# A change to a kernel

A Trainium2 kernel in raw Bass. Each change is traced through the code before it is run; then its result is given, and at the end why.

## The inputs

From the reference program:

~~~python
kernel_name = 'mk_seq_postln_d1_jaxref_r4_95c1f3'
~~~

The reference program's inputs, by name, type and shape:

~~~text
L0_attn_x: float32 [8, 1024, 256]
L0_attn_w_q: float32 [256, 256]
L0_attn_s_q: float32 []
L0_attn_b_q: float32 [256]
L0_attn_w_k: float32 [256, 256]
L0_attn_s_k: float32 []
L0_attn_b_k: float32 [256]
L0_attn_w_v: float32 [256, 256]
L0_attn_s_v: float32 []
L0_attn_b_v: float32 [256]
L0_attn_w_o: float32 [256, 256]
L0_attn_s_o: float32 []
L0_attn_b_o: float32 [256]
L0_ffn_w_gate: float32 [704, 256]
L0_ffn_w_up: float32 [704, 256]
L0_ffn_w_down: float32 [256, 704]
~~~

## The kernel

This version passes the check below. Parts that the changes do not touch are left out, as marked.

~~~python
import itertools
import math
from contextlib import ExitStack
from dataclasses import dataclass
from typing import Callable
import concourse.bass as bass
from concourse import mybir
F32 = mybir.dt.float32
F32R = mybir.dt.float32r
BF16 = mybir.dt.bfloat16
ALU = mybir.AluOpType
ACT = mybir.ActivationFunctionType
AX = mybir.AxisListType
P = 128
BANK = 512
NB, S, H = 8, 1024, 256
T = NB * S
NH, D = 16, 16
I = 704
BLK = 16
HC = H // P
GH = 4
NG = NH // GH
AV = 32
GP = GH // 2
HALF = P // 2
PARTS_Q = (0, 0, 1)
PARTS_K = (0, 1, 0)
SLOTS = len(PARTS_Q)
DV = D + 1
NTILES = T // P
KR = SLOTS * D
KM = KR + 2
SCORE_ORDER = (1, 3, 0, 2)
ALONE_ORDER = (1, 0, 3, 2)
RING = 3
PR = 3
# ... lines 38 to 43 stand in the diff
AHEAD = 6
LEAD = 2 * AHEAD
BQ = 32
ARRIVED = 16 * 2 * (P // BQ)
# ... lines 48 to 64 left out
class At:
    def __init__(self, r, k, unroll):
        self.r, self.k, self.u = r, k, unroll
    def plus(self, d):
        return At(self.r, self.k + d, self.u)
    def lin(self, a, c=0):
        return a * self.k + c if self.r is None else self.r * (a * self.u) + (a * self.k + c)
    def slot(self, n):
        return self.k % n
    def turn(self, n, a, c=0):
        if self.r is None:
            return a * (self.k // n) + c
        return self.r * (a * (self.u // n)) + (a * (self.k // n) + c)
    def ok(self, n):
        return self.r is not None or 0 <= self.k < n
# ... lines 80 to 88 left out
def wait(eng, sem, n):
    if isinstance(n, int):
        if n > 0:
            eng.wait_ge(sem, n)
    else:
        assert n.min_val > 0
        eng.wait_ge(sem, n)
class Chain:
    def __init__(self, eng, sem, per_step, i):
        self.eng, self.sem, self.n, self.per, self.i = eng, sem, 0, per_step, i
# ... lines 99 to 106 left out
def max_column(u):
    half, pair, t = max_tile_at(u)
    return (half * GP + pair) * (S // P) + t
class MaximaOut:
    def __init__(self, turned_rows, mrow, turned, parted, arrived):
        self.turned_rows, self.mrow, self.turned, self.parted, self.arrived = turned_rows, mrow, turned, parted, arrived
    def turn(self, nc, dve, negmax, i):
        wait(dve, self.parted, i.lin(2))
        nc.vector.transpose(self.turned_rows[:, :], negmax[:, i.slot(RING)]).then_inc(self.turned, 1)
    def part(self, nc, pool, i):
        pool.wait_ge(self.turned, i.lin(1, 1))
        wait(pool, self.arrived, i.lin(ARRIVED))
# ... lines 119 to 122 left out
    def into_stack(self, sp, qs, i):
        sp.wait_ge(self.parted, i.lin(2, 2))
        for part in range(2):
            rows = qs[KR + part:P:HALF, i.slot(RING)].bitcast(F32).rearrange("a j (t b q) -> a (j t) b q", b=P // BQ,
                                                                             q=BQ)
            for b in range(P // BQ):
                sp.dma_start(rows[:, :, b, :], self.mrow[b * BQ:(b + 1) * BQ, part].bitcast(F32)
                             ).then_inc(self.arrived, 16)
def build(nc, x, w_q, s_q, b_q, w_k, s_k, b_k, w_v, s_v, b_v, w_o, s_o, b_o, w_gate, w_up, w_down, out):
    x_tok = x.rearrange("b s h -> (b s) h")
    out_tok = out.rearrange("b s h -> (b s) h")
# ... lines 134 to 139 stand in the diff
        local = lambda inner: lambda name, shape, dt=F32: inner.enter_context(nc.sbuf_tensor(name, shape, dt))
        ps = ctx.enter_context(nc.psum_tensor("ps", [P, 8, BANK], F32))
        ident = sb("ident", [P, P])
        wT = sb("wT", [P, 2, HC, H])
        s_all = sb("s_all", [P, 4])
        b_col = sb("b_col", [P, 2, HC])
        b_row = sb("b_row", [P, 2, H])
        amax_w = sb("amax_w", [P, 3, 8 * H // BLK])
        rcp_w = sb("rcp_w", [P, 3, 8 * H // BLK])
        numbers = sb("numbers", [P, 4])
        qs = sb("qs", [P, RING, GP, S], F32R)
        ks = sb("ks", [P, RING, GP, S], F32R)
# ... lines 152 to 155 left out
        craw = sb("craw", [P, QH, BANK])
        sums = sb("sums", [GH * SB, QH, BANK // SB])
        maxima_out = MaximaOut(turned_rows, mrow, sem("mrow_turned"), sem("mrow_parted"), sem("mrow_in"))
        qk_stored = [sem(f"qk_stored{j}") for j in range(2)]
        craw_ready = sem("craw_ready")
# ... lines 161 to 168 stand in the diff
        ffn_w_in = [sem(f"ffn_w_in{j}") for j in range(3)]
        qk_float = sem("qk_float")
        v_ready = sem("v_ready")
        wt_psum = sem("wt_psum")
        wt_ready = sem("wt_ready")
        wt_split = sem("wt_split")
        scales_done = sem("scales_done")
        with ExitStack() as inner:
            sbi = local(inner)
            vals = sbi("vals", [P, NTILES, NH, DV])
            first = project(nc, sbi, sem, x_tok, (w_q, w_k, w_v, w_o), (s_q, s_k, s_v, s_o), (b_q, b_k, b_v, b_o),
# ... lines 180 to 187 stand in the diff
        room = sb("room", [P, PR * GH * BANK])
        fq = sb("fq", [P, 3 * 4 * H])
        wd = sb("wd", [P, HC, I])
# ... lines 191 to 202 stand in the diff
            def _(sp):
                first.sync(sp)
                second.sync(sp)
                third.sync(sp, range(TILES_RUN))
# ... lines 207 to 226 left out
def project(nc, sb, sem, x_tok, ws, ss, bs, ffn_ws, amax_w, rcp_w, scales_done, qk_dram, vals, ps, ident, wT, s_all, b_col, b_row, numbers, weights_in,
            qk_consts_in, vo_consts_in, qs, ks, stack_in, negmax, maxima_out, qk_stored, qk_float, v_ready):
    C = BANK
    NCH = T // C
    TJ = C // P
# ... lines 232 to 235 left out
    MX, QK, VV = 2, 4, 6
# ... lines 237 to 240 left out
    xin = sb("xin", [P, 2, TJ, H])
# ... lines 242 to 255 left out
    x_in = [sem(f"x_in{j}") for j in range(2)]
# ... lines 257 to 274 left out
    def unit_at(u):
        group, n = divmod(u, MU)
# ... lines 277 to 284 left out
        return (At(None, k, 2) for k in range(NCH))
    def load_chunk(eng, i):
        eng.dma_start(xin[:, i.slot(2)], x_tok[bass.ds(i.lin(C), C), :].rearrange("(j p) h -> p j h", p=P)
                      ).then_inc(x_in[i.slot(2)], 16)
    def sync(sp):
# ... lines 290 to 306 left out
        def stage_weights(job):
            if job is None:
                return
            wait(sp, scales_done, 3 * job)
            src = (ffn_ws[2].rearrange("(c p) i -> p c i", p=P) if job == 2
                   else ffn_ws[job].rearrange("(j p) h -> p j h", p=I // 8))
            dst = staged(job).rearrange("p (c i) -> p c i", c=src.shape[1])
            sp.dma_start(dst, src).then_inc(stage_in, 16)
        for i in chunks():
# ... lines 316 to 319 left out
            for m in range(4):
                sp.wait_ge(qk_split, i.lin(4, m + 1))
                half = qk_dram[m // 2].rearrange("t b (c p) n -> b c p t n", p=P)
                half = half[bass.ds(i.turn(2, 1), 1), m % 2, :, :, i.slot(2) * C:(i.slot(2) + 1) * C]
                sp.dma_start(half.rearrange("b p t n -> (b p) t n"),
                             parts[:, i.slot(2), m].bitcast(F32)).then_inc(qk_stored[i.slot(2)], 16)
    def gpsimd(pool):
# ... lines 327 to 334 left out
        for m in range(2, 4):
            pool.dma_start(s_all[:, m:m + 1], ss[m].partition_broadcast(P)).then_inc(vo_consts_in, 16)
            pool.dma_start(b_row[:, m - 2], bs[m].partition_broadcast(P)).then_inc(vo_consts_in, 16)
        pool.wait_ge(ident_ready, 1)
        nc.gpsimd.memset(vals[:, 0:LAST, :, D:DV], 1.0).then_inc(v_ones, 1)
        for n, value in enumerate((EPS, -0.5, 1e-12, FLAT)):
            nc.gpsimd.memset(numbers[:, n:n + 1], value).then_inc(numbers_ready, 1)
        pool.wait_ge(v_ones, 1)
        pool.wait_ge(numbers_ready, 4)
        for half in range(2):
# ... lines 345 to 348 left out
        nc.gpsimd.memset(vals[:, LAST:, :, D:DV], 1.0).then_inc(v_ones, 1)
        maxima_out.part(nc, pool, At(None, 0, RING))
    def tensor(pe):
        def weights_by_input(m):
# ... lines 353 to 355 left out
            for c in range(HC):
                for o in range(HC):
                    last = nc.tensor.transpose(ps[:, w_bank(m), c * H + o * P:c * H + (o + 1) * P],
                                               w_nat[:, m, o, c * P:(c + 1) * P], ident[:, :])
            last.then_inc(wT_psum, 1)
        def transpose_x(i):
            pe.wait_ge(x_in[i.slot(2)], i.turn(2, 16, 16))
            wait(pe, xT_ready, i.lin(1))
            for c in range(HC):
                for j in range(TJ):
                    last = nc.tensor.transpose(ps[:, c, j * P:(j + 1) * P],
                                               xin[:, i.slot(2), j, c * P:(c + 1) * P], ident[:, :])
            last.then_inc(xT_psum, 1)
        def max_unit(i, k):
# ... lines 370 to 372 left out
            group, t, pair, bank = unit_at(u)
            if u % MU == 0:
                pe.wait_ge(stack_in[group], LOADS)
            wait(pe, max_read, u)
            for half in range(2):
                rows = slice(half * HALF, half * HALF + KR)
                last = nc.tensor.matmul(ps[:, MX + half, :], qs[rows, group, pair, t * P:(t + 1) * P],
                                        ks[rows, group, pair, bank * BANK:(bank + 1) * BANK],
                                        start=True, stop=True)
            last.then_inc(max_psum, 1)
        def queries_and_keys(i, m):
            wait(pe, qk_float, i.lin(4, m - 1))
            for n, (a, b) in enumerate(PROJECTED):
# ... lines 386 to 388 left out
                for c in range(HC):
                    last = nc.tensor.matmul(ps[:, QK + m % 2, :], wqk[:, a, m // 2, c, (m % 2) * P:(m % 2 + 1) * P],
                                            x_half[:, i.slot(2), c, :], start=n == 0 and c == 0,
                                            stop=n == len(PROJECTED) - 1 and c == HC - 1)
            last.then_inc(qk_psum, 1)
        def values(i, j):
            if j % 2 == 0:
                wait(pe, v_ready, i.lin(2, j // 2 - 1))
            for c in range(HC):
                last = nc.tensor.matmul(ps[:, VV + j // 2, (j % 2) * H:(j % 2 + 1) * H],
                                        xT[:, i.slot(2), c, j * P:(j + 1) * P], wT[:, 0, c, :],
                                        start=c == 0, stop=c == HC - 1)
            if j % 2 == 1:
                last.then_inc(v_psum, 1)
# ... lines 403 to 439 left out
    def scalar(act):
        def copy_xT(i):
# ... lines 442 to 444 left out
            wait(act, v_psum, i.lin(2, -2))
            nc.scalar.activation(xh[:, i.slot(2)], ps[:, 0:2, :], ACT.Copy).then_inc(xh_ready, 1)
            nc.scalar.activation(xT[:, i.slot(2)], ps[:, 0:2, :], ACT.Copy).then_inc(xT_ready, 1)
        def copy_weights(m):
            act.wait_ge(wT_psum, m + 1)
            dst = wqk[:, 0, m] if m < 2 else wT[:, m - 2]
            nc.scalar.activation(dst, ps[:, w_bank(m), :].rearrange("p (c o) -> p c o", c=HC),
                                 ACT.Copy).then_inc(wT_ready, 1)
        def copy_qk(i, m):
            act.wait_ge(qk_psum, i.lin(4, m + 1))
            wait(act, qk_split, i.lin(4, m - 1))
# ... lines 456 to 465 left out
        for i in chunks():
# ... lines 467 to 470 left out
            wait(act, qk_stored[i.slot(2)], i.turn(2, 64))
# ... lines 472 to 480 left out
    def vector(dve):
        def take_max(i, k):
            u = units(i)[k]
            if u is not None:
                group, t, pair, bank = unit_at(u)
# ... lines 486 to 489 left out
        def whole_max(group, tiles, done):
            whole, first, second = (a.rearrange("p (h t) -> p h t", t=S // P)[:, :, 0:tiles]
                                    for a in (negmax[:, group], halfmax[:, group, 0], halfmax[:, group, 1]))
            dve.wait_ge(max_read, done)
# ... lines 494 to 507 left out
        def weight_scales(job):
# ... lines 509 to 516 left out
            nc.vector.tensor_scalar(amax_w[0:np_, job, 0:nb], amax_w[0:np_, job, 0:nb], 1.0 / 6.0, 1e-12,
                                    ALU.mult, ALU.max).then_inc(scales_done, 1)
            dve.wait_ge(scales_done, 3 * job + 2)
            nc.vector.reciprocal(rcp_w[0:np_, job, 0:nb], amax_w[0:np_, job, 0:nb]).then_inc(scales_done, 1)
        def values(i, n):
            dve.wait_ge(v_psum, i.lin(2, n + 1))
            for j in (2 * n, 2 * n + 1):
                last = nc.vector.scalar_tensor_tensor(
# ... lines 525 to 528 left out
            last.then_inc(v_ready, 1)
# ... lines 530 to 559 left out
def ffn_weight_jobs(wgu, wd):
    np_ = wgu.shape[0]
    return [(wgu[:, 0].rearrange("p j (n e) -> p (j n) e", e=BLK), np_, 8 * H // BLK),
            (wgu[:, 1].rearrange("p j (n e) -> p (j n) e", e=BLK), np_, 8 * H // BLK),
            (wd[:, :, :].rearrange("p c (n e) -> p (c n) e", e=BLK), P, HC * I // BLK)]
def invert_sums(nc, dve, i, sums, craw_stored, rden_ready):
    for qh in range(QH):
        dve.wait_ge(craw_stored[qh], i.lin(32, 32))
    nc.vector.reciprocal(sums[:, :, :], sums[:, :, :]).then_inc(rden_ready, 1)
def store_rden(sp, i, rden_dram, sums, rden_ready, rden_stored):
    sp.wait_ge(rden_ready, i.lin(1, 1))
    n = i.lin(1)
# ... lines 572 to 589 stand in the diff
    part = (PARTS_Q, PARTS_K)[side][j]
    for half in range(2):
        src = groups[part, bass.ds(i.lin(1), 1), half].rearrange("x d j n -> (x d) j n")
        at = half * HALF + j * D
        eng.dma_start(stack[at:at + D, n].bitcast(F32), src).then_inc(stack_in[n], 16)
def load_stacks(eng, i, qk_dram, qs, ks, stack_in):
    for side, stack in enumerate((qs, ks)):
        for j in range(len(PARTS_Q)):
# ... lines 598 to 604 stand in the diff
    SRING = 3
    MX, SC, PV = 0, 4, 7
    WB = I // 8
    FQ_PER_GROUP = 8
    FQ_STEPS = 6 * (2 * len(MIDS) + 5)
    prob = room[:, :].rearrange("p (r h n) -> p r h n", r=PR, h=GH)
    wgu = sb("wgu", [WB, 2, 8, H])
    max_psum = sem("max_psum")
    max_read = sem("max_read")
    score_psum = sem("score_psum")
# ... lines 615 to 620 stand in the diff
        eng.wait_ge(v_ready, 2 * (T // BANK))
    BARE = (NGR - 1) * ST - AHEAD
    BARE_BANKS = (0, 2, 3, 4)
    WT = 5
    PIECES = 2
    FILL_PE = {(NGR - 1) * ST + 2: (1, 0), (NGR - 1) * ST + 3: (1, 1),
               (NGR - 1) * ST + 6: (2, 0), (NGR - 1) * ST + 7: (2, 1)}
    FILL_ACT = {(NGR - 1) * ST + 6: (1, 1), (NGR - 1) * ST + 8: (2, 2), (NGR - 1) * ST + 11: (2, 1)}
    def number(i, s):
        return i.k * ST + s
# ... lines 631 to 648 left out
        return (At(None, k, RING) for k in range(-1, NGR))
    def maxima(i, s):
        if s < ST - AHEAD:
            return i.plus(1), 2 * (s + AHEAD)
        return i.plus(2), 2 * (s - (ST - AHEAD))
    def sync(sp):
        projections_done(sp)
        def store(i, qh):
            sp.wait_ge(craw_ready, i.lin(QH, qh + 1))
            n = i.lin(1)
            sp.dma_start(ctx_dram[bass.ds(n % NG, 1), :, bass.ds((n // NG) * S + qh * BANK, BANK)]
                         .rearrange("a p n -> (a p) n"), craw[:, qh]).then_inc(craw_stored[qh], 16)
            if qh == 0:
# ... lines 662 to 667 stand in the diff
                load_stacks(sp, i.plus(2), qk_dram, qs, ks, stack_in)
            if i.k == 0:
                for j in range(2):
                    sp.dma_start(wgu[:, j], ffn_ws[j].rearrange("(j p) h -> p j h", p=WB)).then_inc(ffn_w_in[j], 16)
# ... lines 672 to 689 stand in the diff
        def max_due(i, u):
            if u == 0:
                pe.wait_ge(stack_in[i.slot(RING)], i.turn(RING, LOADS, LOADS))
            wait(pe, max_read, item[i.k, u] - 1)
        def max_bank(i, u, bank):
            half, pair, t = max_tile_at(u)
            rows = slice(half * HALF, half * HALF + KR)
            return nc.tensor.matmul(ps[:, MX + 2 * (item[i.k, u] % 2) + bank, :],
                                    qs[rows, i.slot(RING), pair, t * P:(t + 1) * P],
                                    ks[rows, i.slot(RING), pair, bank * BANK:(bank + 1) * BANK],
                                    start=True, stop=True)
        def score_tile(i, s, n):
# ... lines 702 to 704 left out
            wait(pe, prob_ready, i.lin(ST * GH, scores_due(i, s, n)))
# ... lines 706 to 710 left out
            qh, kt = divmod(s, KT)
            pair, half = divmod(score_order(i, s)[n], 2)
# ... lines 713 to 717 left out
        def max_and_scores(j, u, ahead, first):
            if j is not None:
                max_due(j, u)
            for bank in range(QH):
                if j is not None:
                    last = max_bank(j, u, bank)
                    if bank == QH - 1:
                        last.then_inc(max_psum, 1)
                if ahead is not None:
                    score_tile(*ahead, first + bank)
        def values(i, s, half):
            qh, kt = divmod(s, KT)
            cols = slice(half * BANK // 2, (half + 1) * BANK // 2)
            if half == 0:
                pe.wait_ge(prob_ready, i.lin(ST * GH, (s + 1) * GH))
                if kt == 0:
                    wait(pe, craw_ready, i.lin(QH, qh))
                if i.k == 0 and s == 0:
                    pe.wait_ge(v_ready, 2 * (T // BANK))
            for h in range(GH):
                last = nc.tensor.matmul(ps[h * AV:h * AV + DV, PV, cols],
# ... lines 739 to 741 left out
            if half == 1:
                last.then_inc(pv_done, 1)
        def weights_across(n):
# ... lines 745 to 750 left out
            if piece == 0:
                wait(pe, wt_split, u)
            for j in range(4 * piece, 4 * piece + 4):
                last = nc.tensor.transpose(ps[:, WT + j // 4, (j % 4) * WB:(j % 4 + 1) * WB],
                                           wgu[:, m, j, c * P:(c + 1) * P], ident[0:WB, 0:WB])
            if piece == PIECES - 1:
                last.then_inc(wt_psum, 1)
# ... lines 758 to 782 left out
        for half in range(2):
            values(At(None, NGR - 1, RING), ST - 1, half)
    def scalar(act):
        def exps(i, s, tiles):
            wait(act, pv_done, i.lin(ST, s - (PR - 1)))
            for n in tiles:
                act.wait_ge(score_psum, i.lin(ST * GH, s * GH + n + 1))
                nc.scalar.activation(prob[:, prob_slot(i, s), score_order(i, s)[n], :],
                                     ps[:, score_bank(i, s, n), :],
                                     ACT.Exp, scale=float(D) ** -0.5).then_inc(prob_ready, 1)
        def copy_values(i, qh):
            act.wait_ge(pv_done, i.lin(ST, (qh + 1) * KT))
            wait(act, craw_stored[qh], i.lin(32))
            nc.scalar.activation(craw[:, qh], ps[:, PV, :], ACT.Copy).then_inc(craw_ready, 1)
        for i in groups():
            for s in range(ST):
                j, t = (i.plus(1), 0) if s == ST - 1 else (i, s + 1)
                before, qh = (i, s // KT - 1) if s else (i.plus(-1), QH - 1)
# ... lines 801 to 812 left out
    def vector(dve):
        def weights_across(u):
            m, c = divmod(u, HC)
            dve.wait_ge(wt_psum, u + 1)
# ... lines 817 to 819 left out
            nc.vector.tensor_copy(high, across).then_inc(wt_ready, 1)
            dve.wait_ge(wt_ready, u + 1)
            nc.vector.tensor_tensor(low, across, high.bitcast(F32), ALU.subtract).then_inc(wt_split, 1)
        for i in groups():
            if i.k < 0:
                continue
            for s in range(ST):
# ... lines 827 to 832 left out
                for u in (first, first + 1):
# ... lines 834 to 839 left out
                    if s == ST - AHEAD and u == 0 and i.ok(NGR - 1):
                        dve.wait_ge(max_read, item[i.k + 1, MU - 1] + 1)
                        maxima_out.turn(nc, dve, negmax, i.plus(1))
        fill.vector(dve, range(FILL))
    def gpsimd(pool):
        n = [0]
        group = [1]
        def link(ins):
            n[0] += 1
            ins.then_inc(fq_chain, 1)
# ... lines 850 to 858 stand in the diff
        for job in range(3):
            pool.wait_ge(ffn_w_in[job], 16)
        for job, half in itertools.product(range(3), range(2)):
            w, np_, nb = ffn_weight_jobs(wgu, wd)[job]
            nb = nb // 2
            blocks = slice(half * nb, (half + 1) * nb)
            w = w[:, blocks]
            norm, mag, tmp = (f[0:np_, 0:nb * BLK].rearrange("p (n e) -> p n e", e=BLK) for f in fq)
            rcp = rcp_w[0:np_, job, blocks].unsqueeze(2).to_broadcast([np_, nb, BLK])
            scale = amax_w[0:np_, job, blocks].unsqueeze(2).to_broadcast([np_, nb, BLK])
            link(nc.gpsimd.tensor_tensor(norm, w, rcp, ALU.mult))
            link(nc.gpsimd.tensor_scalar(w, norm, 0.0, 2.0, ALU.is_gt, ALU.mult))
            link(nc.gpsimd.tensor_tensor(norm, norm, norm, ALU.mult))
            for m, (mid, gain) in enumerate(MIDS):
                dst = mag if m == 0 else tmp
                link(nc.gpsimd.tensor_scalar(dst, norm, mid * mid, gain, ALU.is_gt, ALU.mult))
                if m:
                    link(nc.gpsimd.tensor_tensor(mag, mag, tmp, ALU.add))
            link(nc.gpsimd.tensor_tensor(w, w, mag, ALU.mult))
            link(nc.gpsimd.tensor_tensor(w, w, mag, ALU.subtract))
            link(nc.gpsimd.tensor_tensor(w, w, scale, ALU.mult))
        assert n[0] == FQ_STEPS
        while group[0] < NGR:
            next_maxima()
    return Programs(sync, gpsimd, tensor, scalar, vector)
# ... lines 884 to 891 stand in the diff
    centre = sb("centre", [P, 2, 2])
    bend_of_x = sb("bend_of_x", [P, H])
    bend_of_h = sb("bend_of_h", [P, I])
    xm = sb("xm", [P, H], BF16)
    xqT = sb("xqT", [P, 2, HC, P], F32R)
    blocks = sb("blocks", [P, 2, 3, NBH + NBX])
    hm = sb("hm", [P, 2, I], BF16)
    hg = sb("hg", [P, I])
# ... lines 900 to 915 stand in the diff
            at = taken[0]
            taken[0] = at + math.prod(shape)
            part = room[:, at:taken[0]]
# ... lines 919 to 925 stand in the diff
    x1 = take(U, H)
    xn = take(H)
    xg = take(H)
    xq = take(H)
    take = takes(room)
    sg = take(I)
# ... lines 932 to 938 stand in the diff
    sems = {name: sem(name) for name in names}
    stored = [sem(f"stored{j}") for j in range(2)]
    x_across = ps[:, HT + 1, H:2 * H]
    def due(eng, name, n):
        wait(eng, sems[name], min(n, NT) if isinstance(n, int) else n)
# ... lines 944 to 964 stand in the diff
                sp.dma_start(out_tok[bass.ds(t.lin(P), P), :], fin[:, t.slot(2)]
                             ).then_inc(stored[t.slot(2)], 16)
        for j in range(2):
            sp.wait_ge(stored[j], 16 * (NT // 2))
    def part_of(t, c):
        return slice(0, P) if c < IC - 1 else slice(t.slot(2) * HALF, (t.slot(2) + 1) * HALF)
    def across(t, c):
        if c < IC - 1:
            return slice(0, P), slice(c * P, (c + 1) * P)
# ... lines 974 to 984 stand in the diff
        def gate_and_up(t):
            due(pe, "xqT_ready", t.lin(1, 1))
            due(pe, "h_made", t.lin(1))
            for n0 in range(0, 2 * I, BANK):
                n1 = min(n0 + BANK, 2 * I)
                for n, (a, b) in enumerate(PRODUCTS):
                    for c in range(HC):
                        last = nc.tensor.matmul(ps[:, GU + n0 // BANK, 0:n1 - n0], xqT[:, a, c, :],
                                                wguT[:, b, c, n0:n1], start=n == 0 and c == 0,
                                                stop=n == len(PRODUCTS) - 1 and c == HC - 1)
                if n0 < I <= n1:
                    last.then_inc(sems["gate_psum"], 1)
            last.then_inc(sems["up_psum"], 1)
        def h_by_width(t):
            due(pe, "hq_ready", t.lin(1, 1))
            for c in (4, 5, 0, 1, 2, 3):
                rows, columns = across(t, c)
                last = nc.tensor.transpose(ps[rows, HT + c // 4, (c % 4) * P:(c % 4 + 1) * P],
                                           hq[:, columns], ident[:, :])
                if c in (3, IC - 1):
                    last.then_inc(sems["hT_psum"], 1)
        def wd_across(n):
            pe.wait_ge(wt_ready, 2 * HC + n)
            for c in (2 * n, 2 * n + 1):
                for tile in range(1 if c < IC - 1 else 2):
                    rows, columns = across(At(None, tile, U), c)
                    if tile == 1:
                        pe.wait_ge(craw_ready, QH * NGR)
                    for o in range(HC):
                        last = nc.tensor.transpose(
                            ps[rows, DN[tile], (c % 2) * H + o * P:(c % 2) * H + (o + 1) * P],
                            wd[:, o, columns], ident[:, :])
            last.then_inc(wt_psum, 1)
        def down(t):
            due(pe, "z_used", t.lin(1, -1))
            if t.k == 0:
                pe.wait_ge(wt_ready, 2 * HC + IC // 2)
            for c in (4, 0, 1, 2, 3):
                if c in (4, 0):
                    pe.wait_ge(sems["hT_ready"], t.lin(2, 1 if c == 4 else 2))
                last = nc.tensor.matmul(ps[:, DN[t.slot(2)], 0:H], hT[:, c, :], wdT[:, c, :],
                                        start=c == 4, stop=False)
            last.then_inc(sems["dn_read"], 1)
# ... lines 1028 to 1033 left out
        def x1_by_width(t):
            due(pe, "xq_ready", t.lin(1, 1))
            due(pe, "xqT_ready", t.lin(1))
            wait(pe, sems["hT_ready"], min(t.lin(2, 1 - 2 * 3), 2 * NT))
            for c in range(HC):
                last = nc.tensor.transpose(x_across[:, c * P:(c + 1) * P], xq[:, c * P:(c + 1) * P],
                                           ident[:, :])
            last.then_inc(sems["xt_psum"], 1)
        for i in each(ks):
            order = ((3, x1_by_width), (1, output_projection), (6, down), (3, gate_and_up), (5, h_by_width))
            if i.k == FILL:
                pe.wait_ge(wt_split, 2 * HC)
# ... lines 1046 to 1051 left out
    def scalar(act, ks, lags=range(9)):
# ... lines 1053 to 1057 left out
        def output(t):
            due(act, "rstd2_ready", t.lin(1, 1))
            shift(t, 1, "shift2_chain")
            wait(act, stored[t.slot(2)], t.turn(2, 16))
            nc.scalar.activation(fin[:, t.slot(2)], z[:, t.slot(2)], ACT.Identity, bias=centre[:, 1, 1:2],
                                 scale=rstd[:, 1, 1:2]).then_inc(sems["fin_ready"], 1)
        def x1_normal(t):
# ... lines 1065 to 1067 left out
            nc.scalar.activation(x1[:, t.slot(U)], y[:, :], ACT.Identity, bias=centre[:, 0, 1:2],
                                 scale=rstd[:, 0, 1:2]).then_inc(sems["x1_ready"], 1)
# ... lines 1070 to 1086 left out
        def bend_x(t):
# ... lines 1088 to 1092 left out
            nc.scalar.activation(xm[:, :], bend_of_x[:, :], ACT.Identity,
                                 bias=numbers[:, 3:4]).then_inc(sems["xm_ready"], 1)
        def bend_h(t):
# ... lines 1096 to 1101 left out
            nc.scalar.activation(hm[:, n], bend_of_h[:, :], ACT.Identity,
                                 bias=numbers[:, 3:4]).then_inc(sems["hm_ready"], 1)
        def copy_wd(n):
            act.wait_ge(wt_psum, 2 * HC + n + 1)
            whole = min(2, IC - 1 - 2 * n)
            last = nc.scalar.activation(wdT[:, 2 * n:2 * n + whole, :],
                                        ps[:, DN[0], 0:whole * H].rearrange("p (c o) -> p c o", o=H), ACT.Copy)
            for tile in range(0 if whole == 2 else 2):
                rows = part_of(At(None, tile, U), IC - 1)
                last = nc.scalar.activation(wdT[rows, IC - 1, :], ps[rows, DN[tile], H:2 * H], ACT.Copy)
            last.then_inc(wt_ready, 1)
# ... lines 1113 to 1124 left out
    def vector(dve, ks):
# ... lines 1126 to 1137 left out
        class Grid:
# ... lines 1139 to 1150 left out
            def add(self, bent):
                due(dve, bent, self.t.lin(1, 1))
                return nc.vector.tensor_tensor(self.norm, self.norm, self.magic, ALU.add)
        for i in each(ks):
            if i.k == RDEN_IN:
                invert_sums(nc, dve, At(None, NGR - 1, U), sums, craw_stored, rden_ready)
            t1, t2, t3, t4, t7 = (i.plus(-lag) for lag in (1, 2, 3, 4, 7))
# ... lines 1158 to 1169 left out
            if on3:
                due(dve, "xqT_high", t3.lin(1, 1))
                nc.vector.tensor_tensor(xqT[:, 1].rearrange("p c n -> p (c n)"), x_across,
                                        xqT[:, 0].rearrange("p c n -> p (c n)").bitcast(F32),
                                        ALU.subtract).then_inc(sems["xqT_ready"], 1)
            if on2 or on4:
                which = slice(0 if on4 else NBH, NBH + NBX if on2 else NBH)
                tops, scales, inverses = (blocks[:, i.slot(2), n, which] for n in range(3))
                scale(tops, scales)
                invert(scales, inverses)
            if on2:
                gx.divide().then_inc(sems["xn_ready"], 1)
            if on4:
# ... lines 1183 to 1192 stand in the diff
            if on2:
                gx.add("xm_ready").then_inc(sems["xsum_ready"], 1)
            if on1:
                due(dve, "stats1_ready", t1.lin(1, 1))
                due(dve, "rstd1_ready", t1.lin(1))
                nc.vector.bn_aggr(mv[:, 0], stats[:, 0]).then_inc(sems["mv1_ready"], 1)
            if on2:
                due(dve, "xsum_ready", t2.lin(1, 1))
                due(dve, "xq_ready", t2.lin(1))
                nc.vector.tensor_tensor(xg[:, :], xn[:, :], xm[:, :],
                                        ALU.subtract).then_inc(sems["xgrid_ready"], 1)
            if on7:
                due(dve, "dn_psum", t7.lin(1, 1))
                due(dve, "fin_ready", t7.lin(1, -1))
                nc.vector.tensor_tensor(z[:, t7.slot(2)], ps[:, DN[t7.slot(2)], 0:H], x1[:, t7.slot(U)],
                                        ALU.add).then_inc(sems["z_used"], 1)
            if on4:
                gh.add("hm_ready").then_inc(sems["hsum_ready"], 1)
            if on7:
                due(dve, "z_used", t7.lin(1, 1))
                nc.vector.bn_stats(stats[:, 1], z[:, t7.slot(2)]).then_inc(sems["stats2_ready"], 1)
            if on3:
# ... lines 1215 to 1217 left out
                nc.vector.tensor_tensor(h[:, :], sg[:, :], up, ALU.mult).then_inc(sems["h_made"], 1)
            if on7:
                due(dve, "stats2_ready", t7.lin(1, 1))
                due(dve, "fin_ready", t7.lin(1))
                nc.vector.bn_aggr(mv[:, 1], stats[:, 1]).then_inc(sems["mv2_ready"], 1)
    def gpsimd(pool, ks):
        def power(t, n, chain, name):
            link = Chain(pool, sems[chain], 1, t)
            link(nc.gpsimd.tensor_tensor(rstd[:, n, 0:1], mv[:, n, 1:2], numbers[:, 0:1], ALU.add))
            nc.gpsimd.tensor_tensor(rstd[:, n, 1:2], rstd[:, n, 0:1], numbers[:, 1:2],
# ... lines 1228 to 1246 stand in the diff
                due(pool, "x1_ready", t.lin(1))
                power(t, 0, "pow1_chain", "rstd1_ready")
            t = i.plus(-2)
            if t.ok(NT):
                due(pool, "xgrid_ready", t.lin(1, 1))
                due(pool, "xt_psum", t.lin(1))
                nc.gpsimd.tensor_tensor(xq[:, :].rearrange("p (n e) -> p n e", e=BLK),
                                        xg[:, :].rearrange("p (n e) -> p n e", e=BLK),
                                        xs[:, t.slot(2), 1].unsqueeze(2).to_broadcast([P, NBX, BLK]),
                                        ALU.mult).then_inc(sems["xq_ready"], 1)
            t = i.plus(-4)
            if t.ok(NT):
# ... lines 1259 to 1262 left out
                wait(pool, sems["hT_psum"], t.lin(2))
                nc.gpsimd.tensor_tensor(hq[:, :].rearrange("p (n e) -> p n e", e=BLK),
                                        hg[:, :].rearrange("p (n e) -> p n e", e=BLK),
                                        hs[:, t.slot(2), 1].unsqueeze(2).to_broadcast([P, NBH, BLK]),
                                        ALU.mult).then_inc(sems["hq_ready"], 1)
# ... lines 1268 to 1292 left out
~~~

## The check

Each version is built for the chip and then run in the instruction-level simulator with its race detector on. The run must end, and the outputs must be finite and agree with the reference within bounds. A version can fail by a data race, a semaphore race, a deadlock, NaN or inf, wrong values, a read of memory that it has not written, or a refusal by the build. The simulator fills memory that was never written with NaN and refuses most reads of bytes that still belong to an earlier tile. The race detector takes semaphore waits and drains, with what follows from them, as order. Queue order serves between TensorE's matmuls and transposes, except in the row-tile case below; on another engine it does not order a compute instruction's write after an earlier compute instruction's read, whatever the distance. It also counts as data races, when nothing orders them, two engines on one PSUM bank and 32-partition quadrant, reads included; two matmuls from different row tiles of one tiling mode into one bank and quadrant; and two Pool instructions in which different Q7 cores both read or both write the same 16 partitions, the cores being counted from each operand's start partition. A wait on an engine's compute instruction covers its earlier compute instructions. Most reads of SBUF or PSUM bytes last written under another tensor's name are refused, padding included.

## Change 1, to the kernel above

~~~diff
--- before.py
+++ after.py
@@ -38,6 +38,7 @@
 PAIRS = 3
 LOADS = 16 * 4 * SLOTS
 NGR = NB * NG
+READY = NGR - NG - 1
 QH = S // BANK
 SB = 16
 MU = GH * (S // P)
@@ -134,6 +135,7 @@
     qk_dram = nc.dram_tensor("qk_parts", [2, 2, NB, H, S], F32, kind="Internal").ap()
     ctx_dram = nc.dram_tensor("ctx_raw", [NG, P, T], F32, kind="Internal").ap()
     rden_dram = nc.dram_tensor("rden", [NH, T], F32, kind="Internal").ap()
+    ready_dram = nc.dram_tensor("ready", [READY, P, 2 * HC * 2 * P], F32, kind="Internal").ap()
     with ExitStack() as ctx:
         sb = lambda name, shape, dt=F32: ctx.enter_context(nc.sbuf_tensor(name, shape, dt))
         sem = lambda name: ctx.enter_context(nc.semaphore(name))
@@ -161,8 +163,8 @@
         craw_stored = [sem(f"craw_stored{j}") for j in range(QH)]
         rden_ready = sem("rden_ready")
         rden_stored = sem("rden_stored")
-        c_in = [sem(f"c_in{j}") for j in range(PAIRS)]
-        x_in = [sem(f"x3_in{j}") for j in range(PAIRS)]
+        pair_in = [sem(f"pair_in{j}") for j in range(PAIRS)]
+        passing_stored = sem("passing_stored")
         weights_in = [sem(f"weights_in{j}") for j in range(4)]
         qk_consts_in = [sem(f"qk_consts_in{j}") for j in range(2)]
         vo_consts_in = sem("vo_consts_in")
@@ -180,8 +182,8 @@
                             (w_gate, w_up, w_down), amax_w, rcp_w, scales_done, qk_dram, vals, ps, ident, wT, s_all, b_col, b_row, numbers, weights_in, qk_consts_in,
                             vo_consts_in, qs, ks, stack_in, negmax, maxima_out, qk_stored, qk_float,
                             v_ready)
-        cin = sb("cin", [P, PAIRS, 2, HC, 2 * P])
-        xin = sb("xin3", [P, PAIRS, 2, H])
+        passing = sb("passing", [P, 3, HC, 2 * P])
+        pairs = sb("pairs", [P, PAIRS, 3, HC, 2 * P])
         wguT = sb("wguT", [P, 2, HC, 2 * I], F32R)
         wdT = sb("wdT", [P, (I + P - 1) // P, H])
         buffers = feed_buffers(sb)
@@ -191,12 +193,12 @@
         spare = sb("spare", [P, 1])
         third = feed(nc, sem, room, fq, buffers, x_tok, ctx_dram, rden_dram, out_tok, ps, ident, wT, s_all, b_row,
                      wguT, wd, wdT, wt_psum, wt_ready, wt_split, numbers, sums, craw_ready, craw_stored, rden_ready, rden_stored,
-                     cin, xin, c_in, x_in)
+                     ready_dram, pairs, pair_in, passing_stored)
         with ExitStack() as inner:
             second = attend(nc, local(inner), sem, room, qk_dram, vals, ctx_dram, rden_dram, ps, ident,
                             (w_gate, w_up, w_down), amax_w, rcp_w, scales_done, ffn_w_in, wguT, wdT, qs, ks, stack_in,
                             negmax, maxima_out, qk_stored, qk_float, v_ready, wt_ready, wt_split, craw, sums,
-                            craw_ready, craw_stored, rden_ready, rden_stored, x_tok, cin, xin, c_in, x_in,
+                            craw_ready, craw_stored, rden_ready, rden_stored, x_tok, ready_dram, passing, pairs, pair_in, passing_stored, b_row,
                             [fq[:, j * 4 * H:(j + 1) * 4 * H] for j in range(3)], wd, wt_psum, numbers, spare, third)
         with nc.Block() as block:
             @block.sync
@@ -572,18 +574,20 @@
     for qh in range(QH):
         dst = rden_dram[bass.ds((n % NG) * GH, GH), bass.ds((n // NG) * S + qh * BANK, BANK)]
         sp.dma_start(dst.rearrange("h (s n) -> h s n", s=SB), sums[:, qh]).then_inc(rden_stored, 16)
-def load_context(sp, i, ctx_dram, rden_dram, cin, c_in):
-    n = (i.k // 2) % PAIRS
+def load_raw(sp, p, x_tok, ctx_dram, rden_dram, dst, loaded):
     raw = ctx_dram.rearrange("(c g) (h a) t -> c (g h) a t", c=HC, a=AV)[:, :, 0:D, :]
     rden = rden_dram.rearrange("(c h) t -> c h t", c=HC)
+    tokens = bass.ds(p * 2 * P, 2 * P)
     for c in range(HC):
-        sp.dma_start(cin[:, n, 0, c], raw[c, :, :, bass.ds(i.lin(P), 2 * P)]).then_inc(c_in[n], 16)
-        sp.dma_start(cin[:, n, 1, c], rden[c, :, bass.ds(i.lin(P), 2 * P)].unsqueeze(1)
-                     .to_broadcast([NH // HC, D, 2 * P])).then_inc(c_in[n], 16)
-def load_x(sp, i, x_tok, xin, x_in):
-    n = (i.k // 2) % PAIRS
-    sp.dma_start(xin[:, n], x_tok[bass.ds(i.lin(P), 2 * P), :].rearrange("(j p) h -> p j h", p=P)
-                 ).then_inc(x_in[n], 16)
+        sp.dma_start(dst[:, 0, c], raw[c, :, :, tokens]).then_inc(loaded, 16)
+        sp.dma_start(dst[:, 2, c], rden[c, :, tokens].unsqueeze(1).to_broadcast([NH // HC, D, 2 * P])
+                     ).then_inc(loaded, 16)
+    sp.dma_start(dst[:, 1], x_tok[tokens, :].rearrange("(j p) h -> p j h", p=P)).then_inc(loaded, 16)
+def load_ready(sp, p, ready_dram, pairs, pair_in):
+    sp.dma_start(pairs[:, p % PAIRS, 0:2], ready_dram[p].rearrange("p (a c n) -> p a c n", a=2, c=HC)
+                 ).then_inc(pair_in[p % PAIRS], 16)
+def pair_loads(p):
+    return sum(16 if q < READY else 80 for q in range(p % PAIRS, p + 1, PAIRS))
 def load_stack(eng, i, side, j, qk_dram, stack, stack_in):
     n = i.slot(RING)
     groups = qk_dram[side].rearrange("t b (g j a d) n -> t (b g) a d j n", d=D, a=2, j=GP)
@@ -598,7 +602,7 @@
             load_stack(eng, i, side, j, qk_dram, stack, stack_in)
 def attend(nc, sb, sem, room, qk_dram, vals, ctx_dram, rden_dram, ps, ident, ffn_ws, amax_w, rcp_w,
            scales_done, ffn_w_in, wguT, wdT, qs, ks, stack_in, negmax, maxima_out, qk_stored, qk_float, v_ready, wt_ready, wt_split, craw, sums,
-           craw_ready, craw_stored, rden_ready, rden_stored, x_tok, cin, xin, c_in, x_in, fq, wd,
+           craw_ready, craw_stored, rden_ready, rden_stored, x_tok, ready_dram, passing, pairs, pair_in, passing_stored, b_row, fq, wd,
            wt_psum, numbers, spare, fill):
     KT = S // P
     ST = QH * KT
@@ -615,6 +619,8 @@
     prob_ready = sem("prob_ready")
     pv_done = sem("pv_done")
     fq_chain = sem("fq_chain")
+    passing_in = sem("passing_in")
+    passing_ready = sem("passing_ready")
     def projections_done(eng):
         for j in range(2):
             eng.wait_ge(qk_stored[j], 64 * (T // BANK // 2))
@@ -662,6 +668,17 @@
                 wait(sp, rden_stored, i.lin(16 * QH))
             sp.dma_start(sums[:, qh], craw[D:P:AV, qh, :].rearrange("h (s n) -> h s n", s=SB)
                          ).then_inc(craw_stored[qh], 16)
+        def load_passing(p):
+            done = (p // (NG) + 1) * NG
+            for qh in range(QH):
+                sp.wait_ge(craw_stored[qh], 32 * done)
+            sp.wait_ge(rden_stored, 16 * QH * done)
+            wait(sp, passing_stored, 16 * p)
+            load_raw(sp, p, x_tok, ctx_dram, rden_dram, passing, passing_in)
+        def store_passing(p):
+            sp.wait_ge(passing_ready, 2 * (p + 1))
+            sp.dma_start(ready_dram[p].rearrange("p (a c n) -> p a c n", a=2, c=HC), passing[:, 0:2]
+                         ).then_inc(passing_stored, 16)
         for i in groups():
             if i.ok(NGR - 2):
                 wait(sp, pv_done, i.lin(ST))
@@ -672,18 +689,18 @@
                 sp.dma_start(wd[:, :, :], ffn_ws[2].rearrange("(c p) i -> p c i", p=P)).then_inc(ffn_w_in[2], 16)
             if i.plus(-1).ok(NGR):
                 store_rden(sp, i.plus(-1), rden_dram, sums, rden_ready, rden_stored)
+            if i.plus(-NG - 1).ok(READY):
+                store_passing(i.k - NG - 1)
             if i.ok(NGR):
                 store(i, 0)
+            if i.plus(-NG).ok(READY):
+                load_passing(i.k - NG)
             if i.ok(NGR - 1):
                 maxima_out.into_stack(sp, qs, i.plus(1))
             if i.k == NGR - 3:
-                for qh in range(QH):
-                    sp.wait_ge(craw_stored[qh], 32 * (NGR - NG))
-                sp.wait_ge(rden_stored, 16 * QH * (NGR - NG))
-                sp.wait_ge(pv_done, ST * (NGR - NG))
-                for n in range(0, 2 * PAIRS, 2):
-                    load_context(sp, At(None, n, 2), ctx_dram, rden_dram, cin, c_in)
-                    load_x(sp, At(None, n, 2), x_tok, xin, x_in)
+                sp.wait_ge(passing_stored, 16 * PAIRS)
+                for p in range(PAIRS):
+                    load_ready(sp, p, ready_dram, pairs, pair_in)
             if i.ok(NGR):
                 store(i, 1)
     def tensor(pe):
@@ -850,9 +867,18 @@
             pool.wait_ge(fq_chain, n[0])
             if n[0] % FQ_PER_GROUP == 0:
                 next_maxima()
+        def pass_pair(p):
+            pool.wait_ge(passing_in, 80 * (p + 1))
+            nc.gpsimd.tensor_tensor(passing[:, 0], passing[:, 0], passing[:, 2],
+                                    ALU.mult).then_inc(passing_ready, 1)
+            for j in range(2):
+                last = nc.gpsimd.tensor_tensor(passing[:, 1, j], passing[:, 1, j], b_row[:, 1], ALU.add)
+            last.then_inc(passing_ready, 1)
         def next_maxima():
             maxima_out.part(nc, pool, At(None, group[0], RING))
             group[0] += 1
+            if 0 <= group[0] - 2 - NG < READY:
+                pass_pair(group[0] - 2 - NG)
         next_maxima()
         projections_done(pool)
         pool.wait_ge(scales_done, 9)
@@ -884,8 +910,6 @@
 def feed_buffers(sb):
     IC = (I + P - 1) // P
     NBX, NBH = H // BLK, I // BLK
-    xb = sb("xb", [P, 2, H])
-    ctxT = sb("ctxT", [P, 2, HC, P])
     stats = sb("stats", [P, 2, 6])
     mv = sb("mv", [P, 2, 2])
     rstd = sb("rstd", [P, 2, 2])
@@ -900,16 +924,17 @@
     hq = sb("hq", [P, I])
     hT = sb("hT", [P, IC, P])
     fin = sb("fin", [P, 2, H])
-    return xb, ctxT, stats, mv, rstd, centre, bend_of_x, bend_of_h, xm, xqT, blocks, hm, hg, hq, hT, fin
+    return stats, mv, rstd, centre, bend_of_x, bend_of_h, xm, xqT, blocks, hm, hg, hq, hT, fin
 def feed(nc, sem, room, first_room, buffers, x_tok, ctx_dram, rden_dram, out_tok, ps, ident, wT, s_all, b_row, wguT, wd, wdT,
-         wt_psum, wt_ready, wt_split, numbers, sums, craw_ready, craw_stored, rden_ready, rden_stored, cin, xin, c_in, x_in):
+         wt_psum, wt_ready, wt_split, numbers, sums, craw_ready, craw_stored, rden_ready, rden_stored,
+         ready_dram, pairs, pair_in, passing_stored):
     NT = T // P
     IC = (I + P - 1) // P
     DN, WO, HT, GU = (0, 7), 1, 2, 4
     U = 7
     NBX, NBH = H // BLK, I // BLK
     RDEN_IN, RDEN_OUT = 6, 8
-    RDEN_DUE = NT - S // P - 2 * PAIRS
+    RAW = 2 * READY
     def takes(room):
         taken = [0]
         def take(*shape):
@@ -919,7 +944,7 @@
             return part if len(shape) == 1 else part.rearrange("p (a b) -> p a b", a=shape[0])
         return take
     take = takes(first_room)
-    (xb, ctxT, stats, mv, rstd, centre, bend_of_x, bend_of_h, xm, xqT, blocks, hm, hg, hq, hT, fin) = buffers
+    (stats, mv, rstd, centre, bend_of_x, bend_of_h, xm, xqT, blocks, hm, hg, hq, hT, fin) = buffers
     hs, xs = blocks[:, :, :, 0:NBH], blocks[:, :, :, NBH:NBH + NBX]
     grids = [0]
     y = take(H)
@@ -932,7 +957,7 @@
     h = take(I)
     hn = take(2, I)
     z = take(2, H)
-    names = ("xb_ready ctxT_ready wo_psum wo_used mv1_ready rstd1_ready "
+    names = ("xb_ready ctx_ready wo_psum wo_used mv1_ready rstd1_ready "
              "x1_ready xsum_ready xgrid_ready xq_ready xt_psum xqT_high xqT_ready xn_ready xm_ready xbend_ready hn_ready hm_ready hbend_ready gate_psum up_psum silu_ready h_made "
              "hsum_ready hgrid_ready hq_ready hT_psum hT_ready dn_read dn_psum z_used mv2_ready rstd2_ready fin_ready "
              "stats1_ready stats2_ready grid_chain pow1_chain pow2_chain shift1_chain shift2_chain").split()
@@ -944,21 +969,27 @@
     def each(ks):
         return (At(None, k, U) for k in ks)
     def sync(sp, ks):
-        def load(i):
-            due(sp, "ctxT_ready", i.lin(1, 2 - 2 * PAIRS))
-            load_context(sp, i, ctx_dram, rden_dram, cin, c_in)
-            due(sp, "xb_ready", i.lin(1, 2 - 2 * PAIRS))
-            load_x(sp, i, x_tok, xin, x_in)
+        def load(t):
+            p = t.k // 2
+            due(sp, "wo_used", t.lin(1, 2 - 2 * PAIRS))
+            if p < READY:
+                if p == PAIRS:
+                    sp.wait_ge(passing_stored, 16 * (READY - 1))
+                if p == READY - 1:
+                    sp.wait_ge(passing_stored, 16 * READY)
+                load_ready(sp, p, ready_dram, pairs, pair_in)
+            else:
+                if p == READY:
+                    for qh in range(QH):
+                        sp.wait_ge(craw_stored[qh], 32 * NGR)
+                    sp.wait_ge(rden_stored, 16 * QH * NGR)
+                load_raw(sp, p, x_tok, ctx_dram, rden_dram, pairs[:, p % PAIRS], pair_in[p % PAIRS])
         for i in each(ks):
             if i.k == RDEN_OUT:
                 store_rden(sp, At(None, NGR - 1, U), rden_dram, sums, rden_ready, rden_stored)
             t = i.plus(2 * (PAIRS - 1))
             if i.k % 2 == 0 and i.k > 0 and t.ok(NT):
                 load(t)
-            if i.k == RDEN_DUE:
-                for qh in range(QH):
-                    sp.wait_ge(craw_stored[qh], 32 * NGR)
-                sp.wait_ge(rden_stored, 16 * QH * NGR)
             t = i.plus(-8)
             if t.ok(NT):
                 due(sp, "fin_ready", t.lin(1, 1))
@@ -974,11 +1005,15 @@
         return slice(0, part_of(t, c).stop), slice(I - part_of(t, c).stop, I)
     def tensor(pe, ks, cs=range(HC)):
         def output_projection(t):
+            pair, half = t.k // 2, t.k % 2
             if 0 in cs:
-                due(pe, "ctxT_ready", t.lin(1, 1))
+                if t.k < RAW:
+                    pe.wait_ge(pair_in[pair % PAIRS], pair_loads(pair))
+                else:
+                    pe.wait_ge(sems["ctx_ready"], t.k - RAW + 1)
                 due(pe, "wo_used", t.lin(1))
             for c in cs:
-                last = nc.tensor.matmul(ps[:, WO, 0:H], ctxT[:, t.slot(2), c, :], wT[:, 1, c, :],
+                last = nc.tensor.matmul(ps[:, WO, 0:H], pairs[:, pair % PAIRS, 0, c, half * P:(half + 1) * P], wT[:, 1, c, :],
                                         start=c == 0, stop=c == HC - 1)
             if HC - 1 in cs:
                 last.then_inc(sems["wo_psum"], 1)
@@ -1183,10 +1218,14 @@
                 gh.divide().then_inc(sems["hn_ready"], 1)
             if on1:
                 due(dve, "wo_psum", t1.lin(1, 1))
-                due(dve, "xb_ready", t1.lin(1, 1))
+                pair, half = t1.k // 2, t1.k % 2
+                if t1.k < RAW:
+                    dve.wait_ge(pair_in[pair % PAIRS], pair_loads(pair))
+                else:
+                    dve.wait_ge(sems["xb_ready"], t1.k - RAW + 1)
                 due(dve, "x1_ready", t1.lin(1))
                 nc.vector.scalar_tensor_tensor(out=y[:, :], in0=ps[:, WO, 0:H], scalar=s_all[:, 3:4],
-                                               in1=xb[:, t1.slot(2)], op0=ALU.mult,
+                                               in1=pairs[:, pair % PAIRS, 1, half], op0=ALU.mult,
                                                op1=ALU.add).then_inc(sems["wo_used"], 1)
                 due(dve, "wo_used", t1.lin(1, 1))
                 nc.vector.bn_stats(stats[:, 0], y[:, :]).then_inc(sems["stats1_ready"], 1)
@@ -1228,19 +1267,13 @@
                                     ALU.pow).then_inc(sems[name], 1)
             link.close()
         for i in each(ks):
-            if i.ok(NT):
-                n = i.slot(2)
-                pair, half = (i.k // 2) % PAIRS, i.k % 2
-                pool.wait_ge(c_in[pair], i.turn(2 * PAIRS, 32 * HC, 32 * HC))
-                due(pool, "wo_psum", i.lin(1, -1))
-                raw, rcp = (cin[:, pair, part, :, half * P:(half + 1) * P] for part in range(2))
-                nc.gpsimd.tensor_tensor(ctxT[:, n], raw, rcp,
-                                        ALU.mult).then_inc(sems["ctxT_ready"], 1)
-            if i.ok(NT):
-                pool.wait_ge(x_in[pair], i.turn(2 * PAIRS, 16, 16))
-                due(pool, "wo_used", i.lin(1, -1))
-                nc.gpsimd.tensor_tensor(xb[:, i.slot(2)], xin[:, pair, half], b_row[:, 1],
-                                        ALU.add).then_inc(sems["xb_ready"], 1)
+            if RAW <= i.k < NT:
+                pair, half = i.k // 2, i.k % 2
+                pool.wait_ge(pair_in[pair % PAIRS], pair_loads(pair))
+                raw, rcp = (pairs[:, pair % PAIRS, part, :, half * P:(half + 1) * P] for part in (0, 2))
+                nc.gpsimd.tensor_tensor(raw, raw, rcp, ALU.mult).then_inc(sems["ctx_ready"], 1)
+                with_b = pairs[:, pair % PAIRS, 1, half]
+                nc.gpsimd.tensor_tensor(with_b, with_b, b_row[:, 1], ALU.add).then_inc(sems["xb_ready"], 1)
             t = i.plus(-1)
             if t.ok(NT):
                 due(pool, "mv1_ready", t.lin(1, 1))
~~~

### Trace

1. Hunks in order.
- READY = 32-4-1 = 27. DRAM `ready` is [27, 128, 1024].
- `c_in`/`x_in` become `pair_in` (3) and `passing_stored`.
- `cin` and `xin3` become `passing` [P,3,2,256] and `pairs` [P,3,3,2,256]. Signatures follow.
- `load_raw`, `load_ready` and `pair_loads` replace the old loads.
- attend gains `passing_in`, `passing_ready`, `load_passing`, `store_passing` and `pass_pair`. The preload at k = 29 loses its own `craw_stored`, `rden_stored` and `pv_done` waits.
- feed drops `xb` and `ctxT`. Loads, projection, residual and Pool work are rewritten around RAW = 54.

2. Shapes. `dst[:, 0, c]` is [128,256] against 8x16x256. `dst[:, 1]` is [128,2,256], matching the token view. `ready_dram[p]` splits 1024 = 2x2x256, equal to `passing[:, 0:2]`. `passing[:, 1, j]` and `b_row[:, 1]` are both [128,256]. All operands of the Pool instructions lie in SBUF, which Pool may access.

3. Is the context complete when `load_passing(p)` reads it?
- p=0 at k=4: done=4, so `craw_stored` ≥ 128 and `rden_stored` ≥ 128. Each group gives 32 on each. `store_rden` of group 3 was issued earlier in k=4.
- p=4 at k=8: done=8, and the rden of group 7 has been issued.
- p=26 at k=30: done=28.
- Tokens p*256 lie in batch p//4, groups up to done-1.

At k=4 `store(i, 0)` has already issued group 4's stores on `craw_stored[0]`. Can those meet 128? That store waits `craw_ready`, whose copy waited `craw_stored[0]` ≥ 32*4, so 128 was already complete.

4. The `passing` handshake. Load p gives 5*16 = 80, and Pool waits 80(p+1). It increments `passing_ready` twice, and the last increment covers the unmarked add. The store waits 2(p+1), and load p+1 waits `passing_stored` ≥ 16(p+1) with only p+1 stores issued. No later increment can stand in. Pool's multiply and adds touch disjoint parts. `b_row` follows `projections_done` through `v_ready`; the lines waiting on `vo_consts_in` are left out, and this chain also served the old reader.

5. Deadlock? Pool runs `part(g)` and then `pass_pair(g-5)`. For g=5, `into_stack(5)` at k=4 needs only `part(5)`, and `load_passing(0)` precedes it on SP. `store_passing(0)` at k=5 waits for `pass_pair(0)`, whose data was requested at k=4. Middle: p=12 is loaded at k=16, passed after `part(17)`, stored at k=17. Last: p=26 is loaded at k=30, passed after `part(31)`, stored at k=31. No wait points backwards. `n[0]` is not incremented by the new instructions, so the FQ_STEPS assertion stands.

6. Do `passing` and `pairs` overwrite live data? `vals` is the first inner tensor of the projection scope, with 64*1088 = 69632 bytes, and the new tensors are allocated after that scope closes, though attend still reads `vals`. In stack order `passing` takes bytes 0-6143, inside batch 0 (8 tiles, 8704 bytes). Its first load at k=4 waits `craw_stored` of groups 0-3 on both halves. Those follow the copies out of `PV`, which follow `pv_done`, so batch 0's reads are over.

7. `pairs` takes bytes 6144-24575, reaching tile 22 in batch 2. The `pv_done` wait beside the preload is gone. At k=29 SP has just run `load_passing(25)`, done=28, so `craw_stored` ≥ 896. That covers PV through group 27, as the removed wait did.

8. Later tensors move. `wguT` is 24576-47103 (batch 5 at most) and `wdT` ends at 53248 (batch 6). The buffers follow: `blocks` is 59808-61247 and `hm` starts at 61248. Batch 7 starts at 60928, so the tail of `blocks` slot 1 lies in tile 56. `fill.vector` runs range(FILL); FILL is defined in left-out lines, and the gate wait at `i.k == FILL` suggests 3. Step 2 then uses slot 0, ending at 60528. At step 3, `scale(tops, scales)` comes after the `xqT_high` wait, which follows PE's transpose issued after attend's last `values`. `room` starts near 74816, clear of `vals`.

9. Space grows by 6144-4096 = 2048 bytes. The printed tensors total about 198 KB against about 213 KB usable, so the margin exceeds 5 KiB; projection peak does not grow.

10. The old pool semaphores also ordered scratch. `y` lives in `fq`, used by Pool's quantiser. DVE now waits `wo_psum` and `pair_in`. The preload at k=29 follows `store_passing(24)`, which waited `passing_ready` ≥ 50, hence `part(29)`. With eight steps per group the quantiser must have ended before that: seven midpoints would make 114 steps, 14 calls. MIDS is left out, but even twice as many midpoints would fit. The chain closes `y`, and also `stats` and `rstd`, in batch 6 bytes.

11. Bank 1 (`WO`) was used by maxima. Formerly `ctxT_ready` placed the projection after Pool's `part(31)`, hence after all maxima reads. Now PE waits only `pair_in` and earlier PE waits. Scores in `BARE_BANKS` reuse banks 0, 2 and 3 and must have waited for the units that also read bank 1. Those wait lines, and the place of tile 0's projection, are left out. The printed FILL_PE entries begin at step 498, eight past BARE = 490. No fault is shown.

12. Feed counts. `pair_loads(0)`=16, `pair_loads(26)`=144, `pair_loads(27)`=144+80=224, `pair_loads(31)`=144+160=304. Refill p=3 at i=2 waits `wo_used` ≥ 2: both halves of pair 0 consumed, PE's read included through `wo_psum`. p=30 waits 56, covering tiles 54 and 55, and Pool's reads through `ctx_ready` and `xb_ready`. `passing_stored` waits are 416 at p=3 and 432 at p=26; `load_passing(26)` already waited 416 before store 26 existed.

13. Raw pairs. p=27 at i=50 waits 1024 on `craw_stored` and on `rden_stored`; the last rden store was issued at i=8. Pool multiplies each half once in place. PE waits `ctx_ready` t-53, DVE `xb_ready` t-53: 1 for tile 54, 10 for tile 63. Slice [2] is loaded only for raw pairs and read only there.

14. Weighing: counts, shapes, reuse and progress all close. The riskiest new access is the load into `passing` over `vals`, closed by `sp.wait_ge(craw_stored[qh], 32 * done)`. What remains is the bank 1 order in unprinted lines. The forecast is a pass.

Verdict before the run: it passes the check (chance of passing: 80 in 100).

### Result

The version passed the check. It also gave the right result on a Trainium2 chip.

## Why change 1 passed

A near version failed with a data race:

~~~text
RaceCondition: Single-core race (core 0)
WRITE(room) without proper synchronization with prior op WRITE(vals) which is DVE instruction #201, but this WRITE is only synchronized with DVE instructions through #198.
Prior Instruction I-27495 : DVE TensorScalarPtr out=[dt.float32@vals_set+17136:[[17408, 128], [17, 16], [1, 16]]] in=[dt.float32@ps_set+3840:[[4096, 128], [1, 256]], dt.float32@s_all_set+2:[[4, 128], [1, 1]], dt.float32@b_row_set:[[512, 128], [1, 256]]] op0=AluOpType.mult reverse0=False op1=AluOpType.add reverse1=False apply_transpose=False is_tensor_scalar_addr=False is_scalar_tensor_tensor=True is_tensor_tensor_scan=False negate_second_output=False  update:S[v_ready]++1
[cut]
~~~

From that version to this one:

~~~diff
--- before.py
+++ after.py
@@ -37,7 +37,7 @@
 PR = 3
 PAIRS = 3
-READY = (NB - 1) * S // P // 2
 LOADS = 16 * 4 * SLOTS
 NGR = NB * NG
+READY = NGR - NG - 1
 QH = S // BANK
 SB = 16
@@ -183,4 +183,5 @@
                             vo_consts_in, qs, ks, stack_in, negmax, maxima_out, qk_stored, qk_float,
                             v_ready)
+        passing = sb("passing", [P, 3, HC, 2 * P])
         pairs = sb("pairs", [P, PAIRS, 3, HC, 2 * P])
         wguT = sb("wguT", [P, 2, HC, 2 * I], F32R)
@@ -198,5 +199,5 @@
                             (w_gate, w_up, w_down), amax_w, rcp_w, scales_done, ffn_w_in, wguT, wdT, qs, ks, stack_in,
                             negmax, maxima_out, qk_stored, qk_float, v_ready, wt_ready, wt_split, craw, sums,
-                            craw_ready, craw_stored, rden_ready, rden_stored, x_tok, ready_dram, pairs, pair_in, passing_stored, b_row,
+                            craw_ready, craw_stored, rden_ready, rden_stored, x_tok, ready_dram, passing, pairs, pair_in, passing_stored, b_row,
                             [fq[:, j * 4 * H:(j + 1) * 4 * H] for j in range(3)], wd, wt_psum, numbers, spare, third)
         with nc.Block() as block:
@@ -602,5 +603,5 @@
 def attend(nc, sb, sem, room, qk_dram, vals, ctx_dram, rden_dram, ps, ident, ffn_ws, amax_w, rcp_w,
            scales_done, ffn_w_in, wguT, wdT, qs, ks, stack_in, negmax, maxima_out, qk_stored, qk_float, v_ready, wt_ready, wt_split, craw, sums,
-           craw_ready, craw_stored, rden_ready, rden_stored, x_tok, ready_dram, pairs, pair_in, passing_stored, b_row, fq, wd,
+           craw_ready, craw_stored, rden_ready, rden_stored, x_tok, ready_dram, passing, pairs, pair_in, passing_stored, b_row, fq, wd,
            wt_psum, numbers, spare, fill):
     KT = S // P
@@ -619,5 +620,4 @@
     pv_done = sem("pv_done")
     fq_chain = sem("fq_chain")
-    passing = sb("passing", [P, 3, HC, 2 * P])
     passing_in = sem("passing_in")
     passing_ready = sem("passing_ready")
~~~

The easiest break is where `room` begins. `vals` takes 64 × 1088 = 69632 bytes from the point where the tensors after `project` also start. In this version `passing` (6144) is allocated there, ahead of `pairs`, `wguT`, `wdT` and the feed buffers, so `room` begins at about 74816, past the end of `vals`.

In the near version `passing = sb("passing", ...)` stood in `attend`, where `sb` is the inner scope, opened after `room`. `room` then began about 68672. The message's prior write is at `vals_set+17136`: 17136 = 63 × 272, so tile 63, bytes 68544 to 69631. The two overlap. It carries `v_ready`, and the `room` write was ordered only through DVE #198, short of #201. That writer is not named; likely it is an early Exp into `prob`. The printed `exps` waits `pv_done` and `score_psum`, and among attend's printed PE lines only `values` waits the full `v_ready` count.

The old kernel was protected by space: `cin`, `xin3`, `xb` and `ctxT` held 22528 bytes, putting `room` near 72768. The near version kept only 18432 of `pairs`. The deciding rule, that overlapping bytes need ordered writes, is the check's; the overlap follows from the code. The near version's READY was 28; the message does not involve it.

The trace in hindsight. The deciding step is 8: "`room` starts near 74816, clear of `vals`". The sum recounts: `blocks` at 59808, then 1440, 2816, 2816, 2816, 3072 and 2048 bytes end at 74816, against 69632. Step 14 named another access, `passing` over `vals`, as the riskiest; that one does hold by the `craw_stored` waits.

Step 8's FILL, step 10's MIDS, step 11's bank 1 order and step 4's `vo_consts_in` wait rested on left-out lines. The pass settles bank 1 and the scratch order for the simulator; for the chip the reported right result shows no harm.

To carry over. When a change adds, removes or moves a tensor in a scope whose space reuses a still-live tensor's bytes, sum the offsets of every later tensor and check which of them now start below the live one's end, and whether their first writes wait for its last writes and reads.
